# A change to a kernel

A Trainium2 kernel in raw Bass. Each change is traced through the code before it is run; then its result is given, and at the end why.

## The inputs

From the reference program:

~~~python
kernel_name = 'mk_vit_tower_d1_tok_img512_r4_8e197e'
~~~

The reference program's inputs, by name, type and shape:

~~~text
x: float32 [128, 3, 196, 196]
L0_tok_W: float32 [128, 588]
L0_tok_b: float32 [128]
L0_tok_token: float32 [1, 128]
L0_tok_pos: float32 [197, 128]
L0_attn_q_proj: float32 [8, 128, 16]
L0_attn_k_proj: float32 [8, 128, 16]
L0_attn_v_proj: float32 [8, 128, 16]
L0_attn_q_bias: float32 [8, 16]
L0_attn_k_bias: float32 [8, 16]
L0_attn_v_bias: float32 [8, 16]
L0_attn_out_w: float32 [128, 128]
L0_ffn_W1: float32 [128, 128]
L0_ffn_b1: float32 [128]
L0_ffn_W2: float32 [128, 128]
L0_ffn_b2: float32 [128]
~~~

## The kernel

This version passes the check below. Parts that the changes do not touch are left out, as marked.

~~~python
import concourse.bass as bass
from concourse import mybir
from contextlib import ExitStack
F32 = mybir.dt.float32
F32R = mybir.dt.float32r
ALU = mybir.AluOpType
ACT = mybir.ActivationFunctionType
AX = mybir.AxisListType
B, C, IMG, GRID, D, H, DK = 128, 3, 196, 14, 128, 8, 16
PATCH = IMG // GRID
NPATCH = GRID * GRID
SEQ = NPATCH + 1
W = SEQ + 1
PAIRS = B // 2
SHIFTS = 3
ROWS = C * PATCH
STEPS = -(-PATCH // SHIFTS)
XW = 2 * GRID * IMG
TILE = ((0, 100), (100, 98))
LAP = ((0, 100), (98, 100))
KEYS = (100, 97)
G = 2
Q4 = 4
EPS = 1e-5
UNITS_T = tuple(tuple(divmod(u, 8) for u in us) for us in (
    (6,), (7,), (8,), (9,), (10,), (11,), (12,), (13,), (), (14, 15), (16,), (17,), (18,), (19,), (20,), (21,)))
def vit_kernel(nc, x, wtok, wq, wk, wv, wo, w1, w2, tril_mask, center, mean, ident, pos2, cls_tok, cls_pos,
               cols, vbias, b2, out):
    ctx = ExitStack()
    with ctx:
        def sb(name, shape, dt=F32):
            return ctx.enter_context(nc.sbuf_tensor(name, shape, dt))
        def sem(name):
            return ctx.enter_context(nc.semaphore(name))
# ... lines 35 to 38 left out
        wq_hl, wk_hl = [[sb(f"{w}_{part}", [D, G, 128], F32R) for part in ("hi", "lo")] for w in ("wq", "wk")]
# ... lines 40 to 42 left out
        w1_sb = sb("w1_sb", [D, D])
        w2_sb = sb("w2_sb", [D, D])
        tril_sb = sb("tril_sb", [D, D])
        center_sb = sb("center_sb", [D, D])
        center_r = sb("center_r", [D, D], F32R)
        mean_sb = sb("mean_sb", [D, D])
        ident_sb = sb("ident_sb", [D, D])
        neg_ident = sb("neg_ident", [D, 100], F32R)
        neg_half = sb("neg_half", [100, 4])
# ... lines 52 to 56 left out
        b2_sb = sb("b2_sb", [100, 4 * D])
        tok_b, b1_c = cols_sb[:, 0:1], cols_sb[:, 1:2]
        eps_c = cols_sb[:, 9:10]
# ... lines 60 to 63 left out
        pixels = [sb(f"pixels{p}", [SHIFTS * ROWS, XW]) for p in range(2)]
        h = [sb(f"h{p}", [D, 2, W]) for p in range(2)]
        h_kept = sb("h_kept", [D, 2, W])
        tok_hl = [[sb(f"tok_{part}{i}", [D, 2, W], F32R) for part in ("hi", "lo")] for i in range(2)]
        xc = [sb(f"xc{i}", [D, 2 * W]) for i in range(2)]
        sq = [sb(f"sq{i}", [D, 2 * W]) for i in range(2)]
        var = [sb(f"var{i}", [100, 4]) for i in range(2)]
        rstd = [sb(f"rstd{i}", [100, 4]) for i in range(2)]
        xhat = [sb(f"xhat{i}", [D, 2 * W]) for i in range(2)]
        xhat_hl = [sb(f"xhat_{part}", [D, 2 * W], F32R) for part in ("hi", "lo")]
        q_sub = sb("q_sub", [128, G, 2, W], F32R)
        q_hl = [sb(f"q_hl{p}", [128, 2, G, W], F32R) for p in range(2)]
# ... lines 76 to 83 left out
        inv = sb("inv", [100, 2, G, Q4])
        o_tok = sb("o_tok", [100, 2, D])
        attn = sb("attn", [D, 2, W])
        pool_tick = sb("pool_tick", [128, 3])
        h2 = sb("h2", [D, 2, W])
        gelu = sb("gelu", [D, 2, W])
        out_sb = [sb(f"out_sb{p}", [100, 2, 2, D]) for p in range(2)]
        bank = [ctx.enter_context(nc.psum_tensor(f"bank{n}", [128, 512], F32)) for n in range(8)]
        M = bank[0:4]
        SA, ST = bank[4:6], bank[6:8]
        Q_BANK, K_BANK = (M[1], M[3]), (M[0], M[1])
        const_in, wtok_in = sem("const_in"), sem("wtok_in")
        pixels_in = [sem(f"pixels_in{p}") for p in range(2)]
        shifts_in = [sem(f"shifts_in{p}") for p in range(2)]
        stored = [sem(f"stored{p}") for p in range(2)]
        setup, weight_split = sem("setup"), sem("weight_split")
        tok_done, xc_done = sem("tok_done"), [sem(f"xc_done{i}") for i in range(2)]
        var_done, spread_done = [[sem(f"{s}{i}") for i in range(2)] for s in ("var_done", "spread_done")]
        q_done, k_done, v_done = sem("q_done"), sem("k_done"), sem("v_done")
        score_done = sem("score_done")
        score_t_done = sem("score_t_done")
        max_t_done, pv_done = sem("max_t_done"), sem("pv_done")
        turn_done, unturn_done = sem("turn_done"), sem("unturn_done")
        oproj_done, ffn1_done, ffn2_done = sem("oproj_done"), sem("ffn1_done"), sem("ffn2_done")
        h_ready, h_kept_ready = sem("h_ready"), sem("h_kept_ready")
        sq_ready, var_ready, rstd_ready, xhat_ready = [
            [sem(f"{s}{i}") for i in range(2)] for s in ("sq_ready", "var_ready", "rstd_ready", "xhat_ready")]
        tok_hl_ready = [sem(f"tok_hl_ready{i}") for i in range(2)]
        xc_kept = sem("xc_kept")
        xhat_hl_ready = sem("xhat_hl_ready")
        q_hl_ready, k_raw_ready, v_ready = sem("q_hl_ready"), sem("k_raw_ready"), sem("v_ready")
        max_ready = sem("max_ready")
# ... lines 116 to 118 left out
        h2_ready, out_ready, gelu_ready = sem("h2_ready"), sem("out_ready"), sem("gelu_ready")
# ... lines 120 to 122 left out
        def upto(eng, s, count):
            if not isinstance(count, int) or count > 0:
                eng.wait_ge(s, count)
        def transposed_units(n, s):
            return [(n, 0, u) if m == 2 else (n - 1, m, u) for m, u in UNITS_T[s]]
        def exists(n):
            return not isinstance(n, int) or 0 <= n < PAIRS
# ... lines 130 to 136 left out
            for n in range(2 * loops + 2, PAIRS + 2):
                body(n, n // 2, n % 2)
        consts = [(wq_sb, wq), (wk_sb, wk), (wv_sb, wv), (wo_sb, wo), (w1_raw, w1), (w2_raw, w2),
                  (tril_sb, tril_mask), (center_sb, center), (mean_sb, mean), (ident_sb, ident),
                  (pos_raw, pos2), (cols_sb, cols), (vb_sb, vbias), (b2_sb, b2)]
        CONSTS = 16 * (len(consts) + 2)
        SETUP = 18
        block = ctx.enter_context(nc.Block())
        @block.sync
        def _(sp):
            def load_pixels(n, half, par):
                if not isinstance(n, int) or n >= 2:
                    sp.wait_ge(tok_done, n - 1)
                for m in range(2):
                    for c in range(C):
                        sp.dma_start(
                            pixels[par][PATCH * c:PATCH * (c + 1), m * XW // 2:(m + 1) * XW // 2],
                            x[bass.ds(2 * n + m, 1), c, :, :].rearrange("m (i p) w -> p (m i) w", p=PATCH),
                        ).then_inc(pixels_in[par], 16)
                sp.wait_ge(pixels_in[par], 96 * (half + 1))
                for s in range(1, SHIFTS):
                    sp.dma_start(pixels[par][ROWS * s:ROWS * (s + 1), 0:XW - s],
                                 pixels[par][0:ROWS, s:XW]).then_inc(shifts_in[par], 16)
            def store(n, half, par):
                sp.wait_ge(out_ready, n + 1)
                tokens = out[bass.ds(2 * n, 2), :, :].rearrange("m t d -> t m d")
                for t0, rows, src in ((0, 100, out_sb[par][0:100, :, 0, :]),
                                      (100, 96, out_sb[par][0:96, :, 1, :]),
                                      (196, 1, out_sb[par][96:97, :, 1, :])):
                    sp.dma_start(tokens[t0:t0 + rows, :, :], src).then_inc(stored[par], 16)
            load_pixels(0, 0, 0)
            load_pixels(1, 0, 1)
# ... lines 169 to 180 left out
        def _(pool):
# ... lines 182 to 184 left out
            def inverse_deviation(i, n):
                pool.wait_ge(var_ready[i], n + 1)
                nc.gpsimd.tensor_tensor(rstd[i][:, :], var[i][:, :], neg_half[:, :], ALU.pow).then_inc(rstd_ready[i], 1)
            def keep_h(n, par):
                pool.wait_ge(h_ready, n + 1)
                upto(pool, h2_ready, n)
                carry_waits(1, h_kept_ready, n)
                nc.gpsimd.tensor_copy(h_kept[:, :, :], h[par][:, :, :]).then_inc(h_kept_ready, 1)
            def low_part_of_k(n, par):
                for g in range(G):
                    pool.wait_ge(k_raw_ready, 2 * n + g + 1)
                    carry_waits(2, k_lo_ready, 2 * n + g)
                    nc.gpsimd.tensor_scalar(k_lo[par][:, :, g, :], k_raw[:, g, :, :], mask_lo, one_16,
                                            ALU.mult, ALU.add).then_inc(k_lo_ready, 1)
            def pair(n, half, par):
                if exists(n - 1):
                    keep_h(n - 1, 1 - par)
                if exists(n - 2):
                    inverse_deviation(1, n - 2)
                if exists(n + 1):
                    inverse_deviation(0, n + 1)
                    low_part_of_k(n + 1, 1 - par)
            pool.wait_ge(setup, SETUP)
            inverse_deviation(0, 0)
            low_part_of_k(0, 0)
            over_pairs(pool, pair)
        @block.scalar
        def _(act):
            def copy_and_square(n):
                act.wait_ge(xc_done[1], n + 1)
                upto(act, xhat_ready[1], n)
                nc.scalar.activation(xc[1][:, :], M[1][:, 0:2 * W], ACT.Copy)
                nc.scalar.activation(sq[1][:, :], M[1][:, 0:2 * W], ACT.Square).then_inc(sq_ready[1], 1)
            def variance(n):
                act.wait_ge(var_done[1], n + 1)
                nc.scalar.activation(var[1][:, :], M[1][0:100, 0:4], ACT.Identity, bias=eps_c[0:100, :])\
                    .then_inc(var_ready[1], 1)
            def q_high(n, g):
                act.wait_ge(q_done, 2 * n + g + 1)
                upto(act, q_hl_ready, 2 * n + g - 1)
                nc.scalar.activation(q_sub[:, g, :, :], Q_BANK[g][:, 0:2 * W], ACT.Identity,
                                     bias=qb_hi[:, g:g + 1], scale=mask_hi).then_inc(q_sub_ready, 1)
            def k_high(n, par, g):
                act.wait_ge(k_done, 2 * n + g + 1)
                nc.scalar.activation(k_hi[par][:, :, g, :], K_BANK[g][:, 0:2 * W], ACT.Identity,
                                     bias=kb[g]).then_inc(k_hi_ready, 1)
            def exp(n, m, u):
                kt, j = divmod(u, Q4)
                act.wait_ge(score_t_done, 16 * n + 8 * m + u + 1)
                nc.scalar.activation(probs[m][0:KEYS[kt], kt, j, :], ST[u % 2][0:KEYS[kt], 0:G * W], ACT.Exp,
                                     scale=DK ** -0.5).then_inc(exp_ready, 1)
# ... lines 236 to 239 left out
            def keep_attn(n, m):
                act.wait_ge(unturn_done, 2 * n + m + 1)
                upto(act, oproj_done, n)
                nc.scalar.activation(attn[:, m, :], M[2][:, 0:W], ACT.Copy).then_inc(attn_ready, 1)
# ... lines 244 to 246 left out
            def pair(n, half, par):
                for s in range(16):
                    if s == 7 and exists(n - 2):
                        ffn_gelu(n - 2)
                    if s == 7 and exists(n - 1):
                        copy_o(n - 1, 0)
                    for p, m, u in transposed_units(n, s):
                        if exists(p):
                            exp(p, m, u)
                    if exists(n - 2):
                        if s == 2:
                            copy_and_square(n - 2)
                        if s == 3:
                            variance(n - 2)
                    if s == 9 and exists(n - 1):
                        keep_attn(n - 1, 0)
                    if exists(n + 1):
                        if s in (11, 12):
                            q_high(n + 1, s - 11)
                        if s in (13, 14):
                            k_high(n + 1, 1 - par, s - 13)
                    if s == 11 and exists(n - 1):
                        copy_o(n - 1, 1)
                    if s == 15 and exists(n - 1):
                        keep_attn(n - 1, 1)
# ... lines 272 to 283 left out
        def _(dve):
            def embed(n, par):
                dve.wait_ge(tok_done, n + 1)
                upto(dve, h_kept_ready, n - 1)
                nc.vector.tensor_tensor(h[par][:, :, 1:SEQ], M[0][:, 0:2 * NPATCH].rearrange("p (m t) -> p m t", m=2),
                                        pos_b[:, :, :], ALU.add).then_inc(h_ready, 1)
            def split_tokens(i, ready, tokens, n):
                dve.wait_ge(ready, n + 1)
                upto(dve, xc_done[i], n)
                nc.vector.tensor_copy(tok_hl[i][0][:, :, :], tokens[:, :, :]).then_inc(tok_hl_ready[i], 1)
                dve.wait_ge(tok_hl_ready[i], 2 * n + 1)
                nc.vector.tensor_tensor(tok_hl[i][1][:, :, :], tokens[:, :, :], tok_hl[i][0][:, :, :].bitcast(F32),
                                        ALU.subtract).then_inc(tok_hl_ready[i], 1)
            def copy_and_square(n):
                dve.wait_ge(xc_done[0], n + 1)
                upto(dve, xhat_ready[0], n)
                nc.vector.tensor_copy(xc[0][:, :], M[0][:, 0:2 * W]).then_inc(xc_kept, 1)
                dve.wait_ge(xc_kept, n + 1)
                nc.vector.tensor_tensor(sq[0][:, :], xc[0][:, :], xc[0][:, :], ALU.mult).then_inc(sq_ready[0], 1)
            def variance(n):
                dve.wait_ge(var_done[0], n + 1)
                nc.vector.tensor_scalar(var[0][:, :], M[0][0:100, 0:4], EPS, None, ALU.add).then_inc(var_ready[0], 1)
            def normalise(i, n):
                dve.wait_ge(spread_done[i], n + 1)
                nc.vector.tensor_tensor(xhat[i][:, :], xc[i][:, :], M[i][:, 0:2 * W], ALU.mult).then_inc(xhat_ready[i], 1)
            def split_xhat(n):
                dve.wait_ge(xhat_ready[0], n + 1)
                upto(dve, v_done, n)
                nc.vector.tensor_copy(xhat_hl[0][:, :], xhat[0][:, :]).then_inc(xhat_hl_ready, 1)
                dve.wait_ge(xhat_hl_ready, 2 * n + 1)
                nc.vector.tensor_tensor(xhat_hl[1][:, :], xhat[0][:, :], xhat_hl[0][:, :].bitcast(F32), ALU.subtract)\
                    .then_inc(xhat_hl_ready, 1)
            def q_split(n, par, g):
                dve.wait_ge(q_sub_ready, 2 * n + g + 1)
                upto(dve, q_max_ready, 2 * n - 2)
                nc.vector.scalar_tensor_tensor(
                    out=q_hl[par][:, :, g, :], in0=Q_BANK[g][:, 0:2 * W].rearrange("p (m t) -> p m t", m=2),
                    scalar=qb[g], in1=q_sub[:, g, :, :].bitcast(F32), op0=ALU.add, op1=ALU.subtract)\
                    .then_inc(q_hl_ready, 1)
# ... lines 323 to 346 left out
            def add_max(n, par, m):
                dve.wait_ge(max_t_done, 2 * n + m + 1)
                nc.vector.scalar_tensor_tensor(
                    out=q_max[m][:, :], in0=q_hl[par][:, m, :, :].rearrange("p g t -> p (g t)").bitcast(F32),
                    scalar=mask_lo, in1=M[3][:, 0:G * W], op0=ALU.mult, op1=ALU.add)\
                    .then_inc(q_max_ready, 1)
            def divide(n, m):
                dve.wait_ge(turn_done, 2 * n + m + 1)
                turned = M[2][0:100, :].rearrange("p (t g j r) -> p t g j r", t=2, g=G, j=Q4)
                upto(dve, o_tok_ready, 2 * n + m)
                nc.vector.reciprocal(inv[:, :, :, :], turned[:, :, :, :, DK]).then_inc(inv_ready, 1)
                dve.wait_ge(inv_ready, 2 * n + m + 1)
                nc.vector.tensor_tensor(
                    o_tok[:, :, :].rearrange("p t (h d) -> p (t h) d", d=DK),
                    M[2][0:100, :].rearrange("p (a r) -> p a r", r=32)[:, :, 0:DK],
                    inv[:, :, :, :].rearrange("p t g j -> p (t g j)").unsqueeze(2).to_broadcast([100, 16, DK]),
                    ALU.mult).then_inc(o_tok_ready, 1)
            def residual(n):
                dve.wait_ge(oproj_done, n + 1)
                dve.wait_ge(h_kept_ready, n + 1)
                nc.vector.tensor_tensor(h2[:, :, :], M[1][:, 0:2 * W].rearrange("p (m t) -> p m t", m=2), h_kept[:, :, :],
                                        ALU.add).then_inc(h2_ready, 1)
            def output(n, half, par):
                dve.wait_ge(ffn2_done, n + 1)
                upto(dve, stored[par], 48 * half)
                for tt, rows in enumerate(KEYS):
                    last = nc.vector.tensor_tensor(
                        out_sb[par][0:rows, :, tt, :],
                        M[1][0:rows, :].rearrange("p (m t d) -> p m t d", m=2, t=2)[:, :, tt, :],
                        b2_sb[0:rows, 0:2 * D].rearrange("p (m d) -> p m d", m=2), ALU.add)
                last.then_inc(out_ready, 1)
            def pair(n, half, par):
                for s in range(16):
                    if s == 1 and exists(n - 1):
                        add_max(n - 1, 1 - par, 1)
                    if s == 1 and exists(n - 2):
                        split_tokens(1, h2_ready, h2, n - 2)
                    if s == 9 and exists(n):
                        add_max(n, par, 0)
                    if exists(n):
                        maximum(n, s // 8, s % 8)
                    if exists(n - 2):
                        if s == 0:
                            residual(n - 2)
                        if s == 5:
                            normalise(1, n - 2)
                        if s == 9:
                            output(n - 2, half - 1, par)
                    if s == 13 and exists(n - 1):
                        divide(n - 1, 1)
                    if exists(n + 1):
                        if s == 4:
                            embed(n + 1, 1 - par)
                        if s == 5:
                            split_tokens(0, h_ready, h[1 - par], n + 1)
                        if s == 6:
                            copy_and_square(n + 1)
                        if s == 8:
                            variance(n + 1)
                        if s == 10:
                            normalise(0, n + 1)
                            split_xhat(n + 1)
                        if s in (11, 12):
                            q_split(n + 1, 1 - par, s - 11)
                        if s in (13, 14):
                            k_split(n + 1, 1 - par, s - 13)
                        if s == 15:
                            v_out(n + 1, 1 - par)
                    if s == 8 and exists(n - 1):
                        divide(n - 1, 0)
            nc.vector.memset(pool_tick[:, :], 0.0).then_inc(setup, 1)
            nc.vector.memset(neg_half[:, :], -0.5).then_inc(setup, 1)
            for p in range(2):
                nc.vector.memset(h[p][:, :, W - 1:W], 0.0).then_inc(setup, 1)
                nc.vector.memset(v[p][:, :, :, :, DK:32], 1.0).then_inc(setup, 1)
            for m in range(2):
                nc.vector.memset(row_max[m][:, :, :, :].bitcast(F32), 0.0).then_inc(setup, 1)
            dve.wait_ge(const_in, CONSTS)
            nc.vector.tensor_scalar(pos_b[:, :, :], pos_raw[:, :, :], tok_b, None, ALU.add).then_inc(setup, 1)
            nc.vector.tensor_copy(center_r[:, :], center_sb[:, :]).then_inc(setup, 1)
            for p in range(2):
                for m in range(2):
                    last = nc.vector.tensor_tensor(h[p][:, m, 0:1], cls_raw[:, 0:1], cls_raw[:, 1:2], ALU.add)
                last.then_inc(setup, 1)
            for i, (w, parts) in enumerate(((wq_sb, wq_hl), (wk_sb, wk_hl))):
                nc.vector.tensor_copy(parts[0][:], w[:]).then_inc(weight_split, 1)
                dve.wait_ge(weight_split, i + 1)
                nc.vector.tensor_tensor(parts[1][:], w[:], parts[0][:].bitcast(F32), ALU.subtract).then_inc(setup, 1)
            nc.vector.tensor_tensor(w1_sb[:, :], w1_raw[:, :], tril_sb[:, :], ALU.mult).then_inc(setup, 1)
            nc.vector.tensor_tensor(w2_sb[:, :], w2_raw[:, :], tril_sb[:, :], ALU.mult).then_inc(setup, 1)
            nc.vector.tensor_scalar(neg_ident[:, :], ident_sb[:, 0:100], -1.0, None, ALU.mult).then_inc(setup, 1)
            nc.vector.tensor_scalar(qb_hi[:, :], cols_sb[:, 5:7], mask_hi, None, ALU.mult).then_inc(setup, 1)
            dve.wait_ge(setup, SETUP)
            embed(0, 0)
            split_tokens(0, h_ready, h[0], 0)
            copy_and_square(0)
            variance(0)
            normalise(0, 0)
            split_xhat(0)
            for g in range(G):
                q_split(0, 0, g)
            for g in range(G):
# ... lines 449 to 452 left out
        def _(pe):
            mm = nc.tensor.matmul
            def embed(n, half, par, t):
                rows = min(SHIFTS, PATCH - SHIFTS * t) * ROWS
                if t == 0:
                    pe.wait_ge(shifts_in[par], 32 * (half + 1))
                    upto(pe, k_raw_ready, 2 * n - 1)
                view = pixels[par][:, :].rearrange("p (r j q) -> p r j q", j=GRID, q=PATCH)
                last = mm(M[0][:, 0:2 * NPATCH], wtok_sb[0:rows, t, :], view[0:rows, :, :, SHIFTS * t],
                          start=t == 0, stop=t == STEPS - 1)
                if t == STEPS - 1:
                    last.then_inc(tok_done, 1)
            def centre(i, n):
                pe.wait_ge(tok_hl_ready[i], 2 * n + 2)
                mm(M[i][:, 0:2 * W], center_r[:, :], tok_hl[i][0][:, :, :], start=True, stop=False)
                mm(M[i][:, 0:2 * W], center_r[:, :], tok_hl[i][1][:, :, :], start=False, stop=True)\
                    .then_inc(xc_done[i], 1)
            def variance(i, n):
                pe.wait_ge(sq_ready[i], n + 1)
                for m in range(2):
                    for tt, (t0, rows) in enumerate(LAP):
                        c = 2 * m + tt
                        last = mm(M[i][0:rows, c:c + 1], sq[i][:, m * W + t0:m * W + t0 + rows], mean_sb[:, 0:1],
                                  start=True, stop=True)
                last.then_inc(var_done[i], 1)
            def spread_deviation(i, n):
                pe.wait_ge(rstd_ready[i], n + 1)
                for m in range(2):
                    for tt, (t0, rows) in enumerate(LAP):
                        c = 2 * m + tt
                        last = mm(M[i][:, m * W + t0:m * W + t0 + rows], rstd[i][0:rows, c:c + 1].to_broadcast([rows, D]),
                                  ident_sb[0:rows, 0:rows], is_transpose=True, start=True, stop=True)
                last.then_inc(spread_done[i], 1)
            THREE = ((0, 0), (1, 0), (0, 1))
            def project_q(n, g):
                pe.wait_ge(xhat_hl_ready, 2 * n + 2)
                if g == 0:
                    upto(pe, out_ready, n - 2)
                else:
                    upto(pe, q_max_ready, 2 * n - 1)
                for i, (a, b) in enumerate(THREE):
                    last = mm(Q_BANK[g][:, 0:2 * W], wq_hl[b][:, g, :], xhat_hl[a][:, :], start=i == 0, stop=i == 2)
                last.then_inc(q_done, 1)
            def project_k(n, g):
                if g == 1:
                    pe.wait_ge(q_hl_ready, 2 * n + 1)
                for i, (a, b) in enumerate(THREE):
                    last = mm(K_BANK[g][:, 0:2 * W], wk_hl[b][:, g, :], xhat_hl[a][:, :], start=i == 0, stop=i == 2)
                last.then_inc(k_done, 1)
            def project_v(n):
                pe.wait_ge(q_hl_ready, 2 * n + 2)
                for m in range(2):
                    for kt, (t0, rows) in enumerate(TILE):
                        c = (2 * m + kt) * D
                        last = mm(M[3][0:rows, c:c + D], xhat[0][:, m * W + t0:m * W + t0 + rows], wv_sb[:, :],
                                  start=True, stop=True)
                last.then_inc(v_done, 1)
# ... lines 510 to 522 left out
            def transpose_max(n, m):
                pe.wait_ge(max_ready, 16 * n + 8 * m + 8)
                if m == 0:
                    pe.wait_ge(v_ready, n + 1)
                elif exists(n + 1):
                    pe.wait_ge(v_ready, n + 2)
                for qt, (t0, rows) in enumerate(TILE):
                    for g in range(G):
                        last = mm(M[3][:, g * W + t0:g * W + t0 + rows], row_max[m][0:rows, qt, g, :],
                                  neg_ident[0:rows, 0:rows], start=True, stop=True)
                last.then_inc(max_t_done, 1)
# ... lines 534 to 575 left out
            def project_out(n):
# ... lines 577 to 579 left out
                else:
                    pe.wait_ge(out_ready, n)
                last = mm(M[1][:, 0:2 * W], wo_sb[:, :], attn[:, :, :], start=True, stop=True)
                last.then_inc(oproj_done, 1)
            def ffn1(n):
                pe.wait_ge(xhat_ready[1], n + 1)
                mm(M[1][:, 0:2 * W], w1_sb[:, :], xhat[1][:, :], start=True, stop=True).then_inc(ffn1_done, 1)
            def ffn2(n, m):
                if m == 0:
                    pe.wait_ge(gelu_ready, n + 1)
                for tt, (t0, _) in enumerate(TILE):
                    rows = KEYS[tt]
                    dst = M[1][0:rows, (2 * m + tt) * D:(2 * m + tt + 1) * D]
                    mm(dst, h2[:, m, t0:t0 + rows], ident_sb[:, :], is_transpose=True, start=True, stop=False)
                    last = mm(dst, gelu[:, m, t0:t0 + rows], w2_sb[:, :], start=False, stop=True)
                if m == 1:
                    last.then_inc(ffn2_done, 1)
            def pair(n, half, par):
                half_next = half if par == 0 else half + 1
                for s in range(16):
                    if exists(n):
                        scores(n, par, s // 8, s % 8)
                    if exists(n - 2):
                        if s == 6:
                            ffn1(n - 2)
                    if s == 1 and exists(n - 1):
                        transpose_max(n - 1, 1)
                    if s == 9 and exists(n):
                        transpose_max(n, 0)
                    if s == 10 and exists(n + 1):
                        spread_deviation(0, n + 1)
                    for p, m, u in transposed_units(n, s):
                        if exists(p):
                            scores_t(p, par if p is n else 1 - par, m, u)
                    if s == 5 and exists(n - 2):
                        spread_deviation(1, n - 2)
                    if s == 13 and exists(n - 1):
                        turn_output(n - 1, 1)
                    if exists(n - 1):
                        if s in (5, 7):
                            weigh_v(n - 1, 1 - par, 0, s // 7)
                        if s in (10, 11):
                            weigh_v(n - 1, 1 - par, 1, s - 10)
                    if exists(n + 1):
                        if s < STEPS:
                            embed(n + 1, half_next, 1 - par, s)
                        if s == 6:
                            centre(0, n + 1)
                        if s in (11, 12):
                            project_q(n + 1, s - 11)
                        if s in (13, 14):
                            project_k(n + 1, s - 13)
                        if s == 15:
                            project_v(n + 1)
                    if s == 8 and exists(n + 1):
                        variance(0, n + 1)
                    if exists(n - 2):
                        if s == 0:
                            project_out(n - 2)
                        if s == 2:
                            centre(1, n - 2)
                        if s == 3:
                            variance(1, n - 2)
                        if s in (8, 9):
                            ffn2(n - 2, s - 8)
                    if exists(n - 1):
                        if s == 8:
                            turn_output(n - 1, 0)
                        if s in (9, 15):
                            turn_back(n - 1, s // 15)
            pe.wait_ge(wtok_in, 16)
            for t in range(STEPS):
                embed(0, 0, 0, t)
            pe.wait_ge(setup, SETUP)
            centre(0, 0)
            variance(0, 0)
            spread_deviation(0, 0)
            for g in range(G):
                project_q(0, g)
            for g in range(G):
# ... lines 660 to 662 left out
def _layout(a):
# ... lines 664 to 667 left out
    wtok = np.zeros((SHIFTS, C, PATCH, STEPS, D), f)
# ... lines 669 to 672 left out
    def twice(w):
        w = np.asarray(w).reshape(G, Q4, D, DK).transpose(2, 0, 1, 3)
        return c(np.stack([w, w], axis=3).reshape(D, G, 128))
    def twice_bias(b):
        b = np.asarray(b).reshape(G, Q4, DK)
        return np.stack([b, b], axis=2).reshape(G, 128).transpose(1, 0)
    wo = c(np.asarray(a["L0_attn_out_w"]).reshape(D, DK, H).transpose(2, 1, 0).reshape(D, D))
# ... lines 680 to 691 left out
    cols[:, 9] = EPS
    pos = np.asarray(a["L0_tok_pos"])
    pos_t = pos[1:].transpose(1, 0)
    mean = np.full((D, D), 1.0 / D, f)
    return dict(
        x=np.asarray(a["x"]), wtok=wtok.reshape(SHIFTS * ROWS, STEPS, D),
        wq=twice(a["L0_attn_q_proj"]), wk=twice(a["L0_attn_k_proj"]),
        wv=c(np.asarray(a["L0_attn_v_proj"]).transpose(1, 0, 2).reshape(D, D)),
        wo=wo,
        w1=c(np.asarray(a["L0_ffn_W1"]).transpose(1, 0)), w2=c(np.asarray(a["L0_ffn_W2"]).transpose(1, 0)),
        tril_mask=np.triu(np.ones((D, D), f)), center=np.eye(D, dtype=f) - mean, mean=mean,
        ident=np.eye(D, dtype=f), pos2=c(np.stack([pos_t, pos_t], axis=1)),
        cls_tok=c(np.asarray(a["L0_tok_token"]).reshape(D, 1)), cls_pos=c(pos[0].reshape(D, 1)), cols=cols,
        vbias=c(np.broadcast_to(np.asarray(a["L0_attn_v_bias"]).reshape(1, 1, D), (100, 2, D)).reshape(100, 2 * D)),
        b2=c(np.broadcast_to(np.asarray(a["L0_ffn_b2"]).reshape(1, 1, D), (100, 4, D)).reshape(100, 4 * D)),
    )
def kernel(**inputs):
# ... lines 709 to 714 left out
    for name, a in _layout(inputs).items():
        a = _np.ascontiguousarray(a)
        arrays[f"in_{name}"] = a
        args[name] = nc.dram_tensor(f"in_{name}", a.shape, _mybir.dt.from_np(a.dtype), kind="ExternalInput").ap()
    out = nc.dram_tensor("out_0", (B, SEQ, D), F32, kind="ExternalOutput").ap()
    vit_kernel(nc, out=out, **args)
# ... lines 721 to 723 left out
~~~

## The check

Each version is built for the chip and then run in the instruction-level simulator with its race detector on. The run must end, and the outputs must be finite and agree with the reference within bounds. A version can fail by a data race, a semaphore race, a deadlock, NaN or inf, wrong values, a read of memory that it has not written, or a refusal by the build. The simulator fills memory that was never written with NaN and refuses most reads of bytes that still belong to an earlier tile.

## Change 1, to the kernel above

~~~diff
--- before.py
+++ after.py
@@ -24,7 +24,7 @@
 EPS = 1e-5
 UNITS_T = tuple(tuple(divmod(u, 8) for u in us) for us in (
     (6,), (7,), (8,), (9,), (10,), (11,), (12,), (13,), (), (14, 15), (16,), (17,), (18,), (19,), (20,), (21,)))
-def vit_kernel(nc, x, wtok, wq, wk, wv, wo, w1, w2, tril_mask, center, mean, ident, pos2, cls_tok, cls_pos,
+def vit_kernel(nc, x, wtok, wq, wk, wv, wo, w1, w2, tril_mask, ident, pos2, cls_tok, cls_pos,
                cols, vbias, b2, out):
     ctx = ExitStack()
     with ctx:
@@ -43,9 +43,6 @@
         w1_sb = sb("w1_sb", [D, D])
         w2_sb = sb("w2_sb", [D, D])
         tril_sb = sb("tril_sb", [D, D])
-        center_sb = sb("center_sb", [D, D])
-        center_r = sb("center_r", [D, D], F32R)
-        mean_sb = sb("mean_sb", [D, D])
         ident_sb = sb("ident_sb", [D, D])
         neg_ident = sb("neg_ident", [D, 100], F32R)
         neg_half = sb("neg_half", [100, 4])
@@ -64,11 +61,11 @@
         pixels = [sb(f"pixels{p}", [SHIFTS * ROWS, XW]) for p in range(2)]
         h = [sb(f"h{p}", [D, 2, W]) for p in range(2)]
         h_kept = sb("h_kept", [D, 2, W])
-        tok_hl = [[sb(f"tok_{part}{i}", [D, 2, W], F32R) for part in ("hi", "lo")] for i in range(2)]
-        xc = [sb(f"xc{i}", [D, 2 * W]) for i in range(2)]
-        sq = [sb(f"sq{i}", [D, 2 * W]) for i in range(2)]
+        stats = [sb(f"stats{i}", [100, 4, 6]) for i in range(2)]
+        moments = [sb(f"moments{i}", [100, 4, 2]) for i in range(2)]
         var = [sb(f"var{i}", [100, 4]) for i in range(2)]
         rstd = [sb(f"rstd{i}", [100, 4]) for i in range(2)]
+        x_tok = [sb(f"x_tok{i}", [100, 4, D]) for i in range(2)]
         xhat = [sb(f"xhat{i}", [D, 2 * W]) for i in range(2)]
         xhat_hl = [sb(f"xhat_{part}", [D, 2 * W], F32R) for part in ("hi", "lo")]
         q_sub = sb("q_sub", [128, G, 2, W], F32R)
@@ -84,8 +81,10 @@
         inv = sb("inv", [100, 2, G, Q4])
         o_tok = sb("o_tok", [100, 2, D])
         attn = sb("attn", [D, 2, W])
-        pool_tick = sb("pool_tick", [128, 3])
+        pool_tick, dve_tick = sb("pool_tick", [128, 3]), sb("dve_tick", [128, 3])
         h2 = sb("h2", [D, 2, W])
+        h2_tok = sb("h2_tok", [100, 4 * D])
+        h2_b2 = sb("h2_b2", [100, 4 * D])
         gelu = sb("gelu", [D, 2, W])
         out_sb = [sb(f"out_sb{p}", [100, 2, 2, D]) for p in range(2)]
         bank = [ctx.enter_context(nc.psum_tensor(f"bank{n}", [128, 512], F32)) for n in range(8)]
@@ -97,8 +96,8 @@
         shifts_in = [sem(f"shifts_in{p}") for p in range(2)]
         stored = [sem(f"stored{p}") for p in range(2)]
         setup, weight_split = sem("setup"), sem("weight_split")
-        tok_done, xc_done = sem("tok_done"), [sem(f"xc_done{i}") for i in range(2)]
-        var_done, spread_done = [[sem(f"{s}{i}") for i in range(2)] for s in ("var_done", "spread_done")]
+        tok_done = sem("tok_done")
+        turned_done, xhat_done = [[sem(f"{s}{i}") for i in range(2)] for s in ("turned_done", "xhat_done")]
         q_done, k_done, v_done = sem("q_done"), sem("k_done"), sem("v_done")
         score_done = sem("score_done")
         score_t_done = sem("score_t_done")
@@ -106,10 +105,10 @@
         turn_done, unturn_done = sem("turn_done"), sem("unturn_done")
         oproj_done, ffn1_done, ffn2_done = sem("oproj_done"), sem("ffn1_done"), sem("ffn2_done")
         h_ready, h_kept_ready = sem("h_ready"), sem("h_kept_ready")
-        sq_ready, var_ready, rstd_ready, xhat_ready = [
-            [sem(f"{s}{i}") for i in range(2)] for s in ("sq_ready", "var_ready", "rstd_ready", "xhat_ready")]
-        tok_hl_ready = [sem(f"tok_hl_ready{i}") for i in range(2)]
-        xc_kept = sem("xc_kept")
+        stats_ready, moments_ready, var_ready, rstd_ready, x_tok_ready, xhat_ready = [
+            [sem(f"{s}{i}") for i in range(2)]
+            for s in ("stats_ready", "moments_ready", "var_ready", "rstd_ready", "x_tok_ready", "xhat_ready")]
+        h2_tok_ready, h2_b2_ready = sem("h2_tok_ready"), sem("h2_b2_ready")
         xhat_hl_ready = sem("xhat_hl_ready")
         q_hl_ready, k_raw_ready, v_ready = sem("q_hl_ready"), sem("k_raw_ready"), sem("v_ready")
         max_ready = sem("max_ready")
@@ -137,7 +136,7 @@
             for n in range(2 * loops + 2, PAIRS + 2):
                 body(n, n // 2, n % 2)
         consts = [(wq_sb, wq), (wk_sb, wk), (wv_sb, wv), (wo_sb, wo), (w1_raw, w1), (w2_raw, w2),
-                  (tril_sb, tril_mask), (center_sb, center), (mean_sb, mean), (ident_sb, ident),
+                  (tril_sb, tril_mask), (ident_sb, ident),
                   (pos_raw, pos2), (cols_sb, cols), (vb_sb, vbias), (b2_sb, b2)]
         CONSTS = 16 * (len(consts) + 2)
         SETUP = 18
@@ -161,8 +160,8 @@
                 sp.wait_ge(out_ready, n + 1)
                 tokens = out[bass.ds(2 * n, 2), :, :].rearrange("m t d -> t m d")
                 for t0, rows, src in ((0, 100, out_sb[par][0:100, :, 0, :]),
-                                      (100, 96, out_sb[par][0:96, :, 1, :]),
-                                      (196, 1, out_sb[par][96:97, :, 1, :])):
+                                      (100, 96, out_sb[par][2:98, :, 1, :]),
+                                      (196, 1, out_sb[par][98:99, :, 1, :])):
                     sp.dma_start(tokens[t0:t0 + rows, :, :], src).then_inc(stored[par], 16)
             load_pixels(0, 0, 0)
             load_pixels(1, 0, 1)
@@ -185,6 +184,10 @@
             def inverse_deviation(i, n):
                 pool.wait_ge(var_ready[i], n + 1)
                 nc.gpsimd.tensor_tensor(rstd[i][:, :], var[i][:, :], neg_half[:, :], ALU.pow).then_inc(rstd_ready[i], 1)
+            def add_b2(n):
+                pool.wait_ge(h2_tok_ready, n + 1)
+                upto(pool, out_ready, n)
+                nc.gpsimd.tensor_tensor(h2_b2[:, :], h2_tok[:, :], b2_sb[:, :], ALU.add).then_inc(h2_b2_ready, 1)
             def keep_h(n, par):
                 pool.wait_ge(h_ready, n + 1)
                 upto(pool, h2_ready, n)
@@ -201,6 +204,7 @@
                     keep_h(n - 1, 1 - par)
                 if exists(n - 2):
                     inverse_deviation(1, n - 2)
+                    add_b2(n - 2)
                 if exists(n + 1):
                     inverse_deviation(0, n + 1)
                     low_part_of_k(n + 1, 1 - par)
@@ -210,15 +214,13 @@
             over_pairs(pool, pair)
         @block.scalar
         def _(act):
-            def copy_and_square(n):
-                act.wait_ge(xc_done[1], n + 1)
-                upto(act, xhat_ready[1], n)
-                nc.scalar.activation(xc[1][:, :], M[1][:, 0:2 * W], ACT.Copy)
-                nc.scalar.activation(sq[1][:, :], M[1][:, 0:2 * W], ACT.Square).then_inc(sq_ready[1], 1)
-            def variance(n):
-                act.wait_ge(var_done[1], n + 1)
-                nc.scalar.activation(var[1][:, :], M[1][0:100, 0:4], ACT.Identity, bias=eps_c[0:100, :])\
-                    .then_inc(var_ready[1], 1)
+            def keep_h2_tok(n):
+                act.wait_ge(stats_ready[1], n + 1)
+                upto(act, h2_b2_ready, n)
+                nc.scalar.activation(h2_tok[:, :], M[1][0:100, :], ACT.Copy).then_inc(h2_tok_ready, 1)
+            def keep_xhat(n):
+                act.wait_ge(xhat_done[1], n + 1)
+                nc.scalar.activation(xhat[1][:, :], M[1][:, 0:2 * W], ACT.Copy).then_inc(xhat_ready[1], 1)
             def q_high(n, g):
                 act.wait_ge(q_done, 2 * n + g + 1)
                 upto(act, q_hl_ready, 2 * n + g - 1)
@@ -255,9 +257,9 @@
                             exp(p, m, u)
                     if exists(n - 2):
                         if s == 2:
-                            copy_and_square(n - 2)
-                        if s == 3:
-                            variance(n - 2)
+                            keep_h2_tok(n - 2)
+                        if s == 5:
+                            keep_xhat(n - 2)
                     if s == 9 and exists(n - 1):
                         keep_attn(n - 1, 0)
                     if exists(n + 1):
@@ -287,25 +289,30 @@
                 upto(dve, h_kept_ready, n - 1)
                 nc.vector.tensor_tensor(h[par][:, :, 1:SEQ], M[0][:, 0:2 * NPATCH].rearrange("p (m t) -> p m t", m=2),
                                         pos_b[:, :, :], ALU.add).then_inc(h_ready, 1)
-            def split_tokens(i, ready, tokens, n):
-                dve.wait_ge(ready, n + 1)
-                upto(dve, xc_done[i], n)
-                nc.vector.tensor_copy(tok_hl[i][0][:, :, :], tokens[:, :, :]).then_inc(tok_hl_ready[i], 1)
-                dve.wait_ge(tok_hl_ready[i], 2 * n + 1)
-                nc.vector.tensor_tensor(tok_hl[i][1][:, :, :], tokens[:, :, :], tok_hl[i][0][:, :, :].bitcast(F32),
-                                        ALU.subtract).then_inc(tok_hl_ready[i], 1)
-            def copy_and_square(n):
-                dve.wait_ge(xc_done[0], n + 1)
-                upto(dve, xhat_ready[0], n)
-                nc.vector.tensor_copy(xc[0][:, :], M[0][:, 0:2 * W]).then_inc(xc_kept, 1)
-                dve.wait_ge(xc_kept, n + 1)
-                nc.vector.tensor_tensor(sq[0][:, :], xc[0][:, :], xc[0][:, :], ALU.mult).then_inc(sq_ready[0], 1)
-            def variance(n):
-                dve.wait_ge(var_done[0], n + 1)
-                nc.vector.tensor_scalar(var[0][:, :], M[0][0:100, 0:4], EPS, None, ALU.add).then_inc(var_ready[0], 1)
+            def statistics(i, n):
+                dve.wait_ge(turned_done[i], n + 1)
+                for c in range(4):
+                    last = nc.vector.bn_stats(stats[i][:, c, :], M[i][0:100, c * D:(c + 1) * D])
+                last.then_inc(stats_ready[i], 1)
+                dve.wait_ge(stats_ready[i], n + 1)
+                nc.vector.tensor_tensor(dve_tick[:, i + 1:i + 2], dve_tick[:, 0:1], dve_tick[:, 0:1], ALU.add)
+                for c in range(4):
+                    last = nc.vector.bn_aggr(moments[i][:, c, :], stats[i][:, c, :])
+                last.then_inc(moments_ready[i], 1)
+                dve.wait_ge(moments_ready[i], n + 1)
+                nc.vector.tensor_scalar(var[i][:, :], moments[i][:, :, 1], EPS, None, ALU.add).then_inc(var_ready[i], 1)
             def normalise(i, n):
-                dve.wait_ge(spread_done[i], n + 1)
-                nc.vector.tensor_tensor(xhat[i][:, :], xc[i][:, :], M[i][:, 0:2 * W], ALU.mult).then_inc(xhat_ready[i], 1)
+                dve.wait_ge(rstd_ready[i], n + 1)
+                if i == 1:
+                    dve.wait_ge(h2_tok_ready, n + 1)
+                upto(dve, xhat_done[i], n)
+                for c in range(4):
+                    last = nc.vector.tensor_scalar(x_tok[i][:, c, :], M[i][0:100, c * D:(c + 1) * D],
+                                                   moments[i][:, c, 0:1], rstd[i][:, c:c + 1], ALU.subtract, ALU.mult)
+                last.then_inc(x_tok_ready[i], 1)
+            def keep_xhat(n):
+                dve.wait_ge(xhat_done[0], n + 1)
+                nc.vector.tensor_copy(xhat[0][:, :], M[0][:, 0:2 * W]).then_inc(xhat_ready[0], 1)
             def split_xhat(n):
                 dve.wait_ge(xhat_ready[0], n + 1)
                 upto(dve, v_done, n)
@@ -369,18 +376,14 @@
             def output(n, half, par):
                 dve.wait_ge(ffn2_done, n + 1)
                 upto(dve, stored[par], 48 * half)
-                for tt, rows in enumerate(KEYS):
-                    last = nc.vector.tensor_tensor(
-                        out_sb[par][0:rows, :, tt, :],
-                        M[1][0:rows, :].rearrange("p (m t d) -> p m t d", m=2, t=2)[:, :, tt, :],
-                        b2_sb[0:rows, 0:2 * D].rearrange("p (m d) -> p m d", m=2), ALU.add)
+                dve.wait_ge(h2_b2_ready, n + 1)
+                last = nc.vector.tensor_tensor(out_sb[par][:, :, :, :].rearrange("p m t d -> p (m t d)"), M[1][0:100, :],
+                                               h2_b2[:, :], ALU.add)
                 last.then_inc(out_ready, 1)
             def pair(n, half, par):
                 for s in range(16):
                     if s == 1 and exists(n - 1):
                         add_max(n - 1, 1 - par, 1)
-                    if s == 1 and exists(n - 2):
-                        split_tokens(1, h2_ready, h2, n - 2)
                     if s == 9 and exists(n):
                         add_max(n, par, 0)
                     if exists(n):
@@ -388,23 +391,23 @@
                     if exists(n - 2):
                         if s == 0:
                             residual(n - 2)
-                        if s == 5:
+                        if s == 2:
+                            statistics(1, n - 2)
+                        if s == 3:
                             normalise(1, n - 2)
-                        if s == 9:
-                            output(n - 2, half - 1, par)
+                    if s == 8 and exists(n + 1):
+                        normalise(0, n + 1)
+                    if s == 9 and exists(n - 2):
+                        output(n - 2, half - 1, par)
                     if s == 13 and exists(n - 1):
                         divide(n - 1, 1)
                     if exists(n + 1):
                         if s == 4:
                             embed(n + 1, 1 - par)
-                        if s == 5:
-                            split_tokens(0, h_ready, h[1 - par], n + 1)
                         if s == 6:
-                            copy_and_square(n + 1)
-                        if s == 8:
-                            variance(n + 1)
+                            statistics(0, n + 1)
                         if s == 10:
-                            normalise(0, n + 1)
+                            keep_xhat(n + 1)
                             split_xhat(n + 1)
                         if s in (11, 12):
                             q_split(n + 1, 1 - par, s - 11)
@@ -415,6 +418,7 @@
                     if s == 8 and exists(n - 1):
                         divide(n - 1, 0)
             nc.vector.memset(pool_tick[:, :], 0.0).then_inc(setup, 1)
+            nc.vector.memset(dve_tick[:, :], 0.0).then_inc(setup, 1)
             nc.vector.memset(neg_half[:, :], -0.5).then_inc(setup, 1)
             for p in range(2):
                 nc.vector.memset(h[p][:, :, W - 1:W], 0.0).then_inc(setup, 1)
@@ -423,7 +427,6 @@
                 nc.vector.memset(row_max[m][:, :, :, :].bitcast(F32), 0.0).then_inc(setup, 1)
             dve.wait_ge(const_in, CONSTS)
             nc.vector.tensor_scalar(pos_b[:, :, :], pos_raw[:, :, :], tok_b, None, ALU.add).then_inc(setup, 1)
-            nc.vector.tensor_copy(center_r[:, :], center_sb[:, :]).then_inc(setup, 1)
             for p in range(2):
                 for m in range(2):
                     last = nc.vector.tensor_tensor(h[p][:, m, 0:1], cls_raw[:, 0:1], cls_raw[:, 1:2], ALU.add)
@@ -438,10 +441,9 @@
             nc.vector.tensor_scalar(qb_hi[:, :], cols_sb[:, 5:7], mask_hi, None, ALU.mult).then_inc(setup, 1)
             dve.wait_ge(setup, SETUP)
             embed(0, 0)
-            split_tokens(0, h_ready, h[0], 0)
-            copy_and_square(0)
-            variance(0)
+            statistics(0, 0)
             normalise(0, 0)
+            keep_xhat(0)
             split_xhat(0)
             for g in range(G):
                 q_split(0, 0, g)
@@ -462,27 +464,21 @@
                           start=t == 0, stop=t == STEPS - 1)
                 if t == STEPS - 1:
                     last.then_inc(tok_done, 1)
-            def centre(i, n):
-                pe.wait_ge(tok_hl_ready[i], 2 * n + 2)
-                mm(M[i][:, 0:2 * W], center_r[:, :], tok_hl[i][0][:, :, :], start=True, stop=False)
-                mm(M[i][:, 0:2 * W], center_r[:, :], tok_hl[i][1][:, :, :], start=False, stop=True)\
-                    .then_inc(xc_done[i], 1)
-            def variance(i, n):
-                pe.wait_ge(sq_ready[i], n + 1)
+            def turn_tokens(i, ready, tokens, n):
+                pe.wait_ge(ready, n + 1)
                 for m in range(2):
                     for tt, (t0, rows) in enumerate(LAP):
-                        c = 2 * m + tt
-                        last = mm(M[i][0:rows, c:c + 1], sq[i][:, m * W + t0:m * W + t0 + rows], mean_sb[:, 0:1],
-                                  start=True, stop=True)
-                last.then_inc(var_done[i], 1)
-            def spread_deviation(i, n):
-                pe.wait_ge(rstd_ready[i], n + 1)
+                        c = (2 * m + tt) * D
+                        last = mm(M[i][0:rows, c:c + D], tokens[:, m, t0:t0 + rows], ident_sb[:, :],
+                                  is_transpose=True, start=True, stop=True)
+                last.then_inc(turned_done[i], 1)
+            def turn_xhat(i, n):
+                pe.wait_ge(x_tok_ready[i], n + 1)
                 for m in range(2):
                     for tt, (t0, rows) in enumerate(LAP):
-                        c = 2 * m + tt
-                        last = mm(M[i][:, m * W + t0:m * W + t0 + rows], rstd[i][0:rows, c:c + 1].to_broadcast([rows, D]),
+                        last = mm(M[i][:, m * W + t0:m * W + t0 + rows], x_tok[i][0:rows, 2 * m + tt, :],
                                   ident_sb[0:rows, 0:rows], is_transpose=True, start=True, stop=True)
-                last.then_inc(spread_done[i], 1)
+                last.then_inc(xhat_done[i], 1)
             THREE = ((0, 0), (1, 0), (0, 1))
             def project_q(n, g):
                 pe.wait_ge(xhat_hl_ready, 2 * n + 2)
@@ -587,11 +583,9 @@
             def ffn2(n, m):
                 if m == 0:
                     pe.wait_ge(gelu_ready, n + 1)
-                for tt, (t0, _) in enumerate(TILE):
-                    rows = KEYS[tt]
-                    dst = M[1][0:rows, (2 * m + tt) * D:(2 * m + tt + 1) * D]
-                    mm(dst, h2[:, m, t0:t0 + rows], ident_sb[:, :], is_transpose=True, start=True, stop=False)
-                    last = mm(dst, gelu[:, m, t0:t0 + rows], w2_sb[:, :], start=False, stop=True)
+                for tt, (t0, rows) in enumerate(LAP):
+                    last = mm(M[1][0:rows, (2 * m + tt) * D:(2 * m + tt + 1) * D], gelu[:, m, t0:t0 + rows], w2_sb[:, :],
+                              start=True, stop=True)
                 if m == 1:
                     last.then_inc(ffn2_done, 1)
             def pair(n, half, par):
@@ -599,20 +593,15 @@
                 for s in range(16):
                     if exists(n):
                         scores(n, par, s // 8, s % 8)
-                    if exists(n - 2):
-                        if s == 6:
-                            ffn1(n - 2)
                     if s == 1 and exists(n - 1):
                         transpose_max(n - 1, 1)
                     if s == 9 and exists(n):
                         transpose_max(n, 0)
-                    if s == 10 and exists(n + 1):
-                        spread_deviation(0, n + 1)
                     for p, m, u in transposed_units(n, s):
                         if exists(p):
                             scores_t(p, par if p is n else 1 - par, m, u)
-                    if s == 5 and exists(n - 2):
-                        spread_deviation(1, n - 2)
+                    if s == 10 and exists(n + 1):
+                        turn_xhat(0, n + 1)
                     if s == 13 and exists(n - 1):
                         turn_output(n - 1, 1)
                     if exists(n - 1):
@@ -624,22 +613,22 @@
                         if s < STEPS:
                             embed(n + 1, half_next, 1 - par, s)
                         if s == 6:
-                            centre(0, n + 1)
+                            turn_tokens(0, h_ready, h[1 - par], n + 1)
                         if s in (11, 12):
                             project_q(n + 1, s - 11)
                         if s in (13, 14):
                             project_k(n + 1, s - 13)
                         if s == 15:
                             project_v(n + 1)
-                    if s == 8 and exists(n + 1):
-                        variance(0, n + 1)
                     if exists(n - 2):
                         if s == 0:
                             project_out(n - 2)
-                        if s == 2:
-                            centre(1, n - 2)
-                        if s == 3:
-                            variance(1, n - 2)
+                        if s == 1:
+                            turn_tokens(1, h2_ready, h2, n - 2)
+                        if s == 5:
+                            turn_xhat(1, n - 2)
+                        if s == 6:
+                            ffn1(n - 2)
                         if s in (8, 9):
                             ffn2(n - 2, s - 8)
                     if exists(n - 1):
@@ -651,9 +640,8 @@
             for t in range(STEPS):
                 embed(0, 0, 0, t)
             pe.wait_ge(setup, SETUP)
-            centre(0, 0)
-            variance(0, 0)
-            spread_deviation(0, 0)
+            turn_tokens(0, h_ready, h[0], 0)
+            turn_xhat(0, 0)
             for g in range(G):
                 project_q(0, g)
             for g in range(G):
@@ -692,14 +680,13 @@
     cols[:, 9] = EPS
     pos = np.asarray(a["L0_tok_pos"])
     pos_t = pos[1:].transpose(1, 0)
-    mean = np.full((D, D), 1.0 / D, f)
     return dict(
         x=np.asarray(a["x"]), wtok=wtok.reshape(SHIFTS * ROWS, STEPS, D),
         wq=twice(a["L0_attn_q_proj"]), wk=twice(a["L0_attn_k_proj"]),
         wv=c(np.asarray(a["L0_attn_v_proj"]).transpose(1, 0, 2).reshape(D, D)),
         wo=wo,
         w1=c(np.asarray(a["L0_ffn_W1"]).transpose(1, 0)), w2=c(np.asarray(a["L0_ffn_W2"]).transpose(1, 0)),
-        tril_mask=np.triu(np.ones((D, D), f)), center=np.eye(D, dtype=f) - mean, mean=mean,
+        tril_mask=np.triu(np.ones((D, D), f)),
         ident=np.eye(D, dtype=f), pos2=c(np.stack([pos_t, pos_t], axis=1)),
         cls_tok=c(np.asarray(a["L0_tok_token"]).reshape(D, 1)), cls_pos=c(pos[0].reshape(D, 1)), cols=cols,
         vbias=c(np.broadcast_to(np.asarray(a["L0_attn_v_bias"]).reshape(1, 1, D), (100, 2, D)).reshape(100, 2 * D)),
~~~

### Trace

1. The hunks, in order.
   - Signature, `consts` and `_layout` lose `center` and `mean`; `center_sb`, `center_r`, `mean_sb`, `tok_hl`, `xc` and `sq` go.
   - New SBUF: `stats`, `moments`, `x_tok` (two each), `dve_tick`, `h2_tok`, `h2_b2`.
   - New semaphores: `turned_done`, `xhat_done`, `stats_ready`, `moments_ready`, `x_tok_ready`, `h2_tok_ready`, `h2_b2_ready`.
   - Store: second tile taken from partitions 2:98 and 98:99.
   - Pool: `add_b2`. ACT: `keep_h2_tok`, `keep_xhat` for i = 1.
   - DVE: `statistics`, new `normalise`, `keep_xhat` for i = 0, one-instruction `output`.
   - Setup: `dve_tick` memset in, `center_r` copy out.
   - PE: `turn_tokens`, `turn_xhat`, `ffn2` over `LAP` without the h2 transpose; `ffn1` moves within s = 6.

2. Setup count: three memsets (`pool_tick`, `dve_tick`, `neg_half`), 4 for h and v, 2 for `row_max`, 1 for `pos_b`, 2 for the class token, 2 weight splits, w1, w2, `neg_ident`, `qb_hi`. That is 3+4+2+1+2+2+2+1+1 = 18 = `SETUP`. `CONSTS` follows `len(consts)`. Space per partition falls: 14208 bytes leave, 8460 arrive.

3. Shapes and legality. `turn_tokens` has stationary `[128, 100]`, moving identity `[128, 128]`, output `[100, 128]` at columns 0, 128, 256, 384, so it fills bank 1 or 0 exactly. `turn_xhat` has stationary `[100, 128]`, moving `[100, 100]`, output `[128, 100]`. Columns 98 and 99 of each image are written twice with the same tokens. All operands are fp32, each call has `start=True`, and nothing accumulates. `bn_stats` yields 6 values and `bn_aggr` 2; `moments[:, :, 1]` is the variance. `normalise` has one PSUM tensor and two fp32 pointer scalars; the Trainium skill's VectorE page asks that two such scalars share a dtype, and they do.

4. Bank 1 through body n. `project_out` (s=0) writes; `residual` reads and raises `h2_ready`; `turn_tokens(1)` waits `h2_ready >= n-1` and overwrites. `statistics(1)` waits `turned_done[1]`. Can ACT's copy collide with the DVE reads? `keep_h2_tok` waits `stats_ready[1]`, raised by the last `bn_stats`; the following DVE work of `statistics(1)` is SBUF only until `normalise(1)`, which has `dve.wait_ge(h2_tok_ready, n + 1)`. The skill's PSUM page makes even two simultaneous reads of a bank and quadrant an error, so this wait matters, and it is present.

5. Bank 1 onward: `turn_xhat(1)` waits `x_tok_ready[1]`, after DVE's reads and, through `h2_tok_ready`, after ACT's. ACT `keep_xhat` waits `xhat_done[1]`; `ffn1` waits `xhat_ready[1]`; `ffn2` waits `gelu_ready`; `output` waits `ffn2_done`; `project_q` g=0 waits `out_ready`. `ffn_gelu` is left out, and so is part of `project_out`.

6. Bank 0 for pair n+1: `embed` fills at s=0..4, DVE reads at s=4 and raises `h_ready`, and `turn_tokens(0)` waits that. DVE reads in `statistics` and `normalise`; `turn_xhat(0)` waits `x_tok_ready[0]`; `keep_xhat` reads. `project_k` g=0 rewrites bank 0 with no wait of its own, but `project_q` earlier on PE waited `xhat_hl_ready >= 2n+2`, which DVE raises after `xhat_ready[0]`. Ordered.

7. SBUF reuse.
   - `x_tok`: rewritten after `xhat_done[i] >= n`, the previous PE read.
   - `rstd`: Pool rewrites after the next `var_ready`, which DVE raises behind the previous `normalise`.
   - `var`: DVE rewrites after `normalise` waited for `rstd_ready`.
   - `stats`: its reader `bn_aggr` is awaited through `moments_ready`.
   - `h2_tok`: ACT waits `h2_b2_ready >= n`. `h2_b2`: Pool waits `out_ready >= n`.
   - `xhat[0]`: `keep_xhat` waits `xhat_done[0]`, raised behind the previous `project_v` on PE; MATMULs complete in program order by the skill's TensorE page. `xhat[1]` has the same shape with `ffn1`.
   - `h2`: `ffn2` no longer reads it; the next `residual` waits an `oproj_done` later than `turn_tokens(1)`.
   - `h[par]`: the removed `split_tokens` reader is replaced by PE, and `embed` waits a later `tok_done`.

8. Same-engine read-after-write on DVE: the skill warns that DRAIN does not make it safe. `bn_aggr` follows a wait on `stats_ready`, and `var` and `normalise` follow `moments_ready`. The tick reads column 0, memset before `SETUP` was awaited, and writes column 1 or 2. Could successive ticks of one column conflict? A `moments_ready` wait lies between them, raised by an instruction behind the first tick in the strict-FIFO queue. Closed.

9. Deadlock, middle trip. PE s=1 `turn_tokens(1)` needs DVE s=0. DVE s=2 needs PE s=1 and scores of s=2, first on PE. ACT s=2 needs DVE s=2. Pool: `keep_h(n-1)` needs `h2_ready >= n-1` (DVE s=0), then `inverse_deviation(1)` needs DVE s=2, then `add_b2` needs ACT s=2. DVE s=3 needs Pool and ACT s=2, neither needing later DVE work. PE s=5 needs DVE s=3; ACT s=5 needs PE s=5; PE s=6 `ffn1` needs ACT s=5.
   Does `add_b2` standing ahead of `inverse_deviation(0, n+1)` close a cycle? DVE needs that at s=8, while `add_b2` needs ACT s=2 and `output(n-3)` from the previous body. No. `output` at s=9 needs `h2_b2_ready`, already on its way.
   First trip: PE `turn_tokens(0)` after setup, DVE `statistics`, Pool `inverse_deviation(0, 0)` right after setup, DVE `normalise`, PE `turn_xhat`, DVE `keep_xhat`: a chain. Last bodies n = 64 and 65 skip the n+1 calls on every engine alike, and the n-2 calls stay on all.

10. Values. Tile 1 starts at token 98, so partition 2 is token 100 and partition 98 is token 196, as the store reads. `out_sb` (m t d), `h2_b2` and bank 1 share the order (2m+tt)*128. `output` gives FFN + h2 + b2. Partition 99 is the pad. `ffn2` now reads gelu's column 197, which the old `TILE` and `KEYS` pair did not; whether `ffn_gelu` writes it is left out. Its bank source is written over 0:2W by `ffn1`. The pad of h is memset to zero and eps keeps `rstd` finite; the pad result is never stored.

11. Weighing: every changed bank access and buffer reuse has a wait, the counts agree, and the engine orders hold no cycle. The riskiest new access is ACT's second read of bank 1 beside DVE, closed by `act.wait_ge(stats_ready[1], n + 1)` and `dve.wait_ge(h2_tok_ready, n + 1)`. The remaining doubt is gelu's pad column and the builder's view of the new operands. A pass is expected.

Verdict before the run: it passes the check (chance of passing: 86 in 100).

### Result

The version passed the check.

## Why change 1 passed

A near version failed with a data race:

~~~text
PsumBankConflict: PSUM bank conflict (core 0): Activation READ(bank1) and the earlier DVE READ(bank1) both use PSUM bank 1, partitions 0-31, and nothing orders them: the earlier instruction is DVE instruction #142 and engine Activation is only synchronized with DVE instructions through #136.
Prior Instruction I-1162 : DVE BNStats out=[dt.float32@stats1_set+18:[[24, 100], [1, 6]]] in=[dt.float32@bank1_set+384:[[512, 100], [1, 128]]]  update:S[stats_ready1]++1
[cut]
~~~

From that version to this one:

~~~diff
--- before.py
+++ after.py
@@ -216,5 +216,5 @@
         def _(act):
             def keep_h2_tok(n):
-                act.wait_ge(turned_done[1], n + 1)
+                act.wait_ge(stats_ready[1], n + 1)
                 upto(act, h2_b2_ready, n)
                 nc.scalar.activation(h2_tok[:, :], M[1][0:100, :], ACT.Copy).then_inc(h2_tok_ready, 1)
@@ -304,4 +304,6 @@
             def normalise(i, n):
                 dve.wait_ge(rstd_ready[i], n + 1)
+                if i == 1:
+                    dve.wait_ge(h2_tok_ready, n + 1)
                 upto(dve, xhat_done[i], n)
                 for c in range(4):
@@ -473,6 +475,4 @@
             def turn_xhat(i, n):
                 pe.wait_ge(x_tok_ready[i], n + 1)
-                if i == 1:
-                    pe.wait_ge(h2_tok_ready, n + 1)
                 for m in range(2):
                     for tt, (t0, rows) in enumerate(LAP):
~~~

The easiest place to break is bank 1 after `turn_tokens(1)`, which two engines now read: DVE in `statistics(1)` and `normalise(1)`, ACT in `keep_h2_tok`. The PSUM page (a skill page) says that two different engines on one bank and quadrant collide even when both only read, so a copy needs order against reads too.

Two lines give it. `act.wait_ge(stats_ready[1], n + 1)` starts ACT's copy only after the last `bn_stats`, which raises that semaphore. `dve.wait_ge(h2_tok_ready, n + 1)` holds `normalise(1)` until the copy has ended. `turn_xhat(1)` then waits `x_tok_ready[1]`, which comes after both engines' reads.

In the near version ACT waited `turned_done[1]`, the same PE event that releases DVE. The message names an Activation READ of bank1 against DVE instruction #142, READ(bank1), with ACT synchronised with DVE only through #136. The prior instruction shown is I-1162, a `BNStats` reading bank1 at +384, the fourth 128-column block, and raising `stats_ready1`. The first differing line orders exactly that pair. The second orders ACT's copy against `normalise(1)`; the near version leaves that pair unordered too, but the message shown does not name it.

On a chip. No chip run of this version is shown, and a pass in the simulator leaves that open.

The trace in hindsight. The forecast was right. Step 4 decided it: it named ACT and DVE both reading bank 1, cited the read-read rule and named the wait on either side; step 5 carried the order on to PE's overwrite. The recounted figures agree: 18 setup increments, 14208 bytes out and 8460 in, token 196 on partition 98.

Step 4's "SBUF only until `normalise(1)`" is partly a guess: `maximum(n, 0, 3)` runs in between, and its body is left out. Steps 5 and 10 mark `ffn_gelu` as left out, and step 5 also part of `project_out`.

The pass settles, for the simulator, both doubts of step 11: gelu's pad column and the builder's view of the new operands.

To carry over. When a change gives a second engine a read of a PSUM bank, check that it waits for the first engine's last read there, not merely for the matmul that filled the bank, and that the first engine's next read waits for it in turn.
